# A change to a kernel

A Trainium2 kernel in raw Bass. Each change is traced through the code before it is run; then its result is given, and at the end why.

## The inputs

From the reference program:

~~~python
kernel_name = 'mk_flamingo_gated_d1_seqx_r8_ae7b15'
~~~

The reference program's inputs, by name, type and shape:

~~~text
x: float32 [8, 256, 256]
ctx_1024: float32 [8, 1601, 128]
g_xattn: float32 [1]
g_ffn: float32 [1]
L0_xattn_Wq: float32 [256, 2048]
L0_xattn_Wk: float32 [128, 2048]
L0_xattn_Wv: float32 [128, 2048]
L0_xattn_Wo: float32 [2048, 256]
L0_xattn_gq: float32 [128]
L0_xattn_gk: float32 [128]
L0_ffn_router_w: float32 [8, 256]
L0_ffn_gate_up_proj: float32 [8, 256, 1024]
L0_ffn_down_proj: float32 [8, 512, 256]
L0_ffn_shared_gate_w: float32 [256, 512]
L0_ffn_shared_up_w: float32 [256, 512]
L0_ffn_shared_down_w: float32 [512, 256]
~~~

## The kernel

This version passes the check below. Parts that the changes do not touch are left out, as marked.

~~~python
from contextlib import ExitStack
import concourse.bass as bass
from concourse import mybir
F32 = mybir.dt.float32
F16 = mybir.dt.float16
BF16 = mybir.dt.bfloat16
I32 = mybir.dt.int32
ALU = mybir.AluOpType
ACT = mybir.ActivationFunctionType
X = mybir.AxisListType.X
ds = bass.ds
P = 128
# ... lines 13 to 17 left out
class Chain:
    def __init__(self, eng, sem, base=0, carrier=None):
        self.eng, self.sem, self.base, self.n, self.carrier = eng, sem, base, 0, carrier
    def __call__(self, ins):
        self.n += 1
        ins.then_inc(self.sem, 1)
        self.eng.wait_ge(self.sem, self.base + self.n)
        if self.carrier is not None:
            self.eng.sem_inc(self.carrier, 1)
def among_first(t, n):
    return type(t) is int and t < n
def flamingo_layer(nc, x, ctx, g_xattn, g_ffn, Wq, Wk, Wv, Wo, gq, gk,
                   router_w, gate_up, down, sh_gate, sh_up, sh_down, out):
    B, SQ, DM = x.shape
    KV, DC = ctx.shape[1], ctx.shape[2]
    D = gq.shape[0]
    H = Wq.shape[1] // D
    QT, KT = SQ // P, DM // P
    NT = B * QT
    FT = KV // P
    LAST = KV - FT * P
    NKT = FT + 1
    NG = (NKT + 1) // 2
# ... lines 41 to 44 left out
    WC = KT * F2 + FTT * DM
    HG = H // 2
    NS = NT + E - 1
    RANKS_AFTER = 2
    FIRST = 10
    assert DC == P and D == P and SQ == 256 and H % 2 == 0
# ... lines 51 to 65 stand in the diff
        def sem(name):
            return top.enter_context(nc.semaphore(name))
        def sb(name, shape, dt, stack=top):
            return stack.enter_context(nc.sbuf_tensor(name, shape, dt))
        x_all = sb("x_all", [P, NT, DM], F32)
        ident = sb("ident", [P, P], F32)
        zeros = sb("zeros", [P, DM], F32)
        before = sb("before", [P, P], BF16)
# ... lines 74 to 80 left out
        ssc = sb("ssc", [P, 3, NKT * H], F32)
# ... lines 82 to 84 left out
        rs_rows = sb("rs_rows", [HG, SQ], F32)
        att = ExitStack()
        wq_hi = sb("wq_hi", [P, KT, INNER], F16, att)
        wq_lo = sb("wq_lo", [P, KT, INNER], F16, att)
        wk_hi = sb("wk_hi", [P, INNER], F16, att)
        wk_lo = sb("wk_lo", [P, INNER], F16, att)
        wkt_hi = sb("wkt_hi", [P, H, P], F16, att)
        wkt_lo = sb("wkt_lo", [P, H, P], F16, att)
        vo_hi = sb("vo_hi", [P, H, DM], F16, att)
        vo_lo = sb("vo_lo", [P, H, DM], F16, att)
# ... lines 95 to 102 stand in the diff
        SP = [[sb(f"sp{u}{t}", [P, KV], F32, att) for t in range(QT)] for u in range(2)]
        RK = [sb(f"rk_bcast{u}", [P, KV], F32, att) for u in range(2)]
        pt_hi = sb("pt_hi", [P, NG, 2, SQ], F16, att)
# ... lines 106 to 114 stand in the diff
        rq = sb("rq", [P, QT, H], F32, att)
        nrq = sb("nrq", [P, QT, H], F32, att)
        mx4 = sb("mx4", [P, QT, 4], F32, att)
        mx = sb("mx", [P, QT], F32, att)
        nbias = sb("nbias", [P, QT], F32, att)
        psum_p = sb("psum_p", [P, 2, QT], F32, att)
        rden = sb("rden", [P, QT], F32, att)
        ot_hi = sb("ot_hi", [P, SQ], F16, att)
        ot_lo = sb("ot_lo", [P, SQ], F16, att)
        att.close()
        ffn = ExitStack()
        xn2 = sb("xn2", [P, NT, DM], F32, ffn)
        xt_hi = sb("xt_hi", [P, NT, KT, P], F16, ffn)
        xt_lo = sb("xt_lo", [P, NT, KT, P], F16, ffn)
        w16 = sb("w16", [P, E + 1, 2, WC], F16, ffn)
# ... lines 130 to 132 left out
        ht_hi = sb("ht_hi", [P, 2, FTT, P], F16, ffn)
        ht_lo = sb("ht_lo", [P, 2, FTT, P], F16, ffn)
        xs_in = sb("xs_in", [P, 2, DM], F32, ffn)
        xs_hi = sb("xs_hi", [P, 2, KT, P], F16, ffn)
        xs_lo = sb("xs_lo", [P, 2, KT, P], F16, ffn)
# ... lines 138 to 140 left out
        rwt_hi = sb("rwt_hi", [P, KT, E], F16, ffn)
        rwt_lo = sb("rwt_lo", [P, KT, E], F16, ffn)
# ... lines 143 to 157 left out
        rk_dram = nc.dram_tensor("keys_inverse_norms", [H, KV], F32).ap()
        w16_dram = nc.dram_tensor("split_weights", [(E + 1) * P, 2 * WC], F16).ap()
# ... lines 160 to 164 left out
        bank = [top.enter_context(nc.psum_tensor(f"bank{i}", [P, 512], F32)) for i in range(8)]
        S_BANK, T_BANK, O_BANK, V_BANK = bank[0:3], bank[3:6], bank[6], bank[7]
        X_BANK = bank[7]
        logit_ps = X_BANK[:, KT * E:(KT + NT) * E]
        rank_ps = X_BANK[:, (KT + NT) * E:(KT + 3 * NT) * E]
        ld = {n: sem("ld_" + n) for n in ("x", "small", "wk", "wv", "wo", "wq")}
        c_done = sem("consts_done")
        w_split, wk_t, wk_ts, wv_t, wv_ts, vo_ps, vo_s = map(sem, (
# ... lines 173 to 186 stand in the diff
        f_small, f_w0, f_w1, f_xn, f_tp, f_thi, f_tlo, f_rt, f_rtc, f_lg, f_lgc, f_sel = map(sem, (
            "f_small", "f_w0", "f_w1", "f_xn", "f_tp", "f_thi", "f_tlo", "f_rt", "f_rtc", "f_lg",
            "f_lgc", "f_sel"))
        f_g, f_gu, f_silu, f_h, f_ht, f_hhi, f_hlo, f_y, f_acc, f_chain = map(sem, (
            "f_g", "f_gu", "f_silu", "f_h", "f_ht", "f_hhi", "f_hlo", "f_y", "f_acc", "f_chain"))
        f_xld, f_yst = [sem("f_xs_loaded0"), sem("f_xs_loaded1")], [sem("f_ys_stored0"), sem("f_ys_stored1")]
        f_gat = [sem(f"f_gathered{n}") for n in range(4)]
        f_onehot, f_rank, f_pos, f_owner, f_xr, f_zero, f_scat, f_xsp, f_xsh, f_xsl, f_done = map(
            sem, ("f_onehot", "f_rank", "f_pos", "f_owner", "f_xr", "f_zero", "f_scattered", "f_xs_ps",
                  "f_xs_hi", "f_xs_lo", "f_done"))
# ... lines 197 to 203 stand in the diff
        POOL_STEPS = 12 + 2 * (12 + 1)
        NEWTON = 3
        gcol_s, vo_h = sem("gcol_ready"), sem("vo_hi_done")
        block = top.enter_context(nc.Block())
        stage_wk = [SP[0][0][:, 0:1024], SP[0][1][:, 0:1024]]
        stage_wv = [SP[1][0][:, 0:1024], SP[1][1][:, 0:1024]]
        stage_wo = [a[:, :, :].rearrange("p h q -> p (h q)").bitcast(F32) for a in (qp_hi, qp_lo)]
        wvt = RK
        four = lambda h: slice((h % 8) * P, (h % 8 + 4) * P)
# ... lines 213 to 216 left out
        def group_parts(g):
            if 2 * g + 1 < FT:
                return [(P, slice(0, 2))]
            return [(KROWS[2 * g + i], slice(i, i + 1)) for i in range(2) if 2 * g + i < NKT]
# ... lines 221 to 235 left out
                chain(pool.tensor_tensor(y, y, t, ALU.mult))
        CONSTS = 9
        @block.sync
        def _(sp):
            def load_ctx(b):
                sp.dma_start(ctx_f[:, 0:FT, :], ctx[ds(b, 1), 0:FT * P, :].rearrange("a (t p) c -> p (a t) c", p=P)
# ... lines 242 to 247 stand in the diff
            sp.dma_start(gcol[:, 1:2], gk.rearrange("(d a) -> d a", a=1)).then_inc(ld["small"], 16)
            sp.dma_start(gates[:, 0:1], g_xattn.rearrange("(a b) -> a b", a=1).broadcast_to([P, 1])).then_inc(ld["small"], 16)
            sp.dma_start(gates[:, 1:2], g_ffn.rearrange("(a b) -> a b", a=1).broadcast_to([P, 1])).then_inc(ld["small"], 16)
            sp.dma_start(x_all[:, :, :], x.rearrange("b (t p) m -> p (b t) m", p=P)).then_inc(ld["x"], 16)
            for k in range(2):
                sp.dma_start(stage_wv[k], Wv[:, k * 1024:(k + 1) * 1024]).then_inc(ld["wv"], 16)
# ... lines 254 to 257 left out
            for k in range(KT):
                for s in range(2):
                    n = 2 * k + s
                    buf = (stage_wk + stage_wv)[n]
                    if n == 0:
                        sp.wait_ge(wk_t, 4)
# ... lines 264 to 269 stand in the diff
            def load_rk(b, h, u):
                sp.wait_ge(s_scd, (b * H if among_first(h, 2) else b * H + h - 1) * 8 + 16)
                sp.dma_start(RK[u][:, :], rk_dram[ds(h, 1), :].broadcast_to([P, KV])).then_inc(rk_ld[u], 16)
            def batch_loads(b, last=False):
                sp.wait_ge(rkt_c, 4 * b + 5)
                sp.dma_start(rk_dram, rkt[:, :]).then_inc(rk_stored, 16)
                sp.wait_ge(rk_stored, 16 * b + 16)
                for h in range(2):
                    load_rk(b, h, h)
                if not last:
                    sp.wait_ge(ctx_free, b + 1)
                    load_ctx(b + 1)
# ... lines 282 to 287 stand in the diff
            w16_rows = w16_dram.rearrange("(e p) c -> p e c", p=P)
            sp.wait_ge(s_acc, B * H + 1)
            sp.dma_start(rw, router_w).then_inc(f_small, 16)
            sp.wait_ge(w_stored, 16 * (E + 1) * CHUNKS)
            sp.dma_start(w16[:, E, :, :].rearrange("p s c -> p (s c)"), w16_rows[:, E, :]).then_inc(f_w0, 16)
# ... lines 293 to 316 left out
        def _(pool):
            pool.memset(ident[:, :], 0.0).then_inc(c_done, 1)
            pool.wait_ge(c_done, 1)
            pool.affine_select(out=ident[:, :], in_=ident[:, :], compare_op=ALU.not_equal, fill=1.0, base=0,
# ... lines 321 to 325 left out
            for k in range(2):
                cols = slice(k * 1024, (k + 1) * 1024)
                pool.wait_ge(w_hi_s, k + 1)
                pool.tensor_tensor(wk_lo[:, cols], stage_wk[k], wk_hi[:, cols], ALU.subtract).then_inc(w_split, 1)
# ... lines 330 to 338 left out
            for i in range(4):
                k, cols = i // 2, slice(i % 2 * 1024, (i % 2 + 1) * 1024)
                pool.wait_ge(w_hi_s, i + 3)
                pool.tensor_tensor(wq_lo[:, k, cols], (stage_wk + stage_wv)[i], wq_hi[:, k, cols], ALU.subtract
# ... lines 343 to 345 left out
            w_16 = flat[:, CHUNK:2 * CHUNK].bitcast(F16).rearrange("p (s c) -> p s c", s=2)
            assert E % B == 0 and KT * F2 % CHUNK == 0 and CHUNK % DM == 0
            def split_weights(e, gate, up, down_w, n):
                for c in range(CHUNKS):
# ... lines 350 to 363 left out
                    pool.sem_inc(paced_pool, 1)
                    pool.tensor_copy(w_16[:, 0, :], w_f).then_inc(w_chain, 1)
                    pool.wait_ge(w_chain, (n + c) * 2 + 1)
                    pool.tensor_tensor(w_16[:, 1, :], w_f, w_16[:, 0, :], ALU.subtract).then_inc(w_chain, 1)
# ... lines 368 to 371 left out
            with pool.Fori(0, B) as b:
                chain = Chain(pool, pool_chain, b * POOL_STEPS, carrier=paced_pool)
                v, y, w = ssc[:, 0, :], ssc[:, 1, :], ssc[:, 2, :]
                pool.wait_ge(rk_guess, b + 1)
                pool.sem_inc(paced_pool, 1)
                newton(pool, chain, v, y, w)
                pool.sem_inc(rk_ready, 1)
                v, y, w = rs3[:, 0, :], rs3[:, 1, :], rs3[:, 2, :]
                for g in range(2):
                    heads = slice(g * HG, (g + 1) * HG)
                    pool.wait_ge(rq_guess, 2 * b + g + 1)
                    pool.sem_inc(paced_pool, 1)
# ... lines 384 to 405 left out
        def _(pe):
            pe.wait_ge(c_done, 2)
            pe.wait_ge(ld["wk"], 32)
            for h in range(0, H, 4):
                for i in range(4):
                    m = pe.transpose(bank[h // 4][:, i * P:(i + 1) * P],
                                     stage_wk[h // 8][:, (h % 8 + i) * P:(h % 8 + i + 1) * P], ident[:, :])
                m.then_inc(wk_t, 1)
            pe.wait_ge(ld["wv"], 32)
            for h in range(0, H, 4):
                pe.wait_ge(wk_ts, h // 4 + 1)
                for i in range(4):
                    m = pe.transpose(bank[h // 4][:, i * P:(i + 1) * P],
                                     stage_wv[h // 8][:, (h % 8 + i) * P:(h % 8 + i + 1) * P], ident[:, :])
# ... lines 420 to 431 left out
            for b in range(B):
# ... lines 433 to 435 left out
                for k in range(KT):
                    for t in range(QT):
                        m = pe.transpose(bank[5 + 2 * (b % 2)][:, k * SQ + t * P:k * SQ + (t + 1) * P],
                                         xn[:, (b * QT + t) % 4, k * P:(k + 1) * P], ident[:, :])
                m.then_inc(xt_ps, 1)
            pe.wait_ge(c_done, CONSTS)
# ... lines 442 to 458 stand in the diff
                    cols = ds(t * P, r)
# ... lines 460 to 466 stand in the diff
                    last_head()
# ... lines 468 to 475 stand in the diff
                    pe.wait_ge(q_lo_s, b * H + h + 1)
                    for k in range(KT):
                        cols = slice(k * SQ, (k + 1) * SQ)
                        m = splits3(pe, bank[u][:, 0:SQ],
                                    (wq_hi[:, k, ds(h * P, P)], wq_lo[:, k, ds(h * P, P)]),
# ... lines 481 to 483 left out
                def q_sums(h):
                    pe.wait_ge(q_sq_s, b * H + h + 1)
                    pe.sem_inc(paced_pe, 1)
                    if h == HG:
                        pe.wait_ge(rq_sum, 2 * b + 1)
                    pe.matmul(bank[6][0:HG, 0:SQ], one_col[:, HG - 1 - h % HG:2 * HG - 1 - h % HG], q_sq[:, h % 4, :],
                              start=(h % HG == 0), stop=(h % HG == HG - 1)).then_inc(rq_ps, 1)
                def q_sums_t(g, ps):
                    pe.wait_ge(rq_sum, 2 * b + g + 1)
                    pe.sem_inc(paced_pe, 1)
                    for t in range(QT):
                        m = pe.transpose(ps[:, t * HG:(t + 1) * HG], rs_rows[:, t * P:(t + 1) * P], ident[0:HG, 0:HG])
                    m.then_inc(rq_t, 1)
                def qp_mm(h, u):
                    pe.wait_ge(q_lo_s, b * H + h + 5)
                    pe.wait_ge(qp_lo_s, b * H + h + 1)
                    if h == HG + 1:
                        q_sums_t(0, bank[5][:, SQ:])
                    splits3(pe, bank[4 + u % 2][:, 0:SQ], (wkt_hi[:, ds(h, 1), :], wkt_lo[:, ds(h, 1), :]),
                            (q_hi[:, u, :], q_lo[:, u, :])).then_inc(qp_ps, 1)
                def rk_rows(c):
# ... lines 505 to 507 left out
                    pe.wait_ge(rkt_c, 4 * b + c + 1)
                    pe.sem_inc(paced_pe, 1)
                    for t in range(4 * c, min(4 * c + 4, NKT)):
                        r, o = KROWS[t], (t - 4 * c) * P
                        m = pe.transpose(bank[7][0:H, o:o + r], ssc[0:r, 1, t * H:(t + 1) * H], ident[0:r, 0:r])
                    m.then_inc(rkt_tp, 1)
                for u in range(2):
                    pe.wait_ge(kn_sq, (b + 1) * NKT * 4 + u + 1)
                    q_mm(u, u)
                pe.wait_ge(kn_sq, (b + 1) * NKT * 4 + 4)
                pe.wait_ge(s_ol, b * H + 1)
                pe.sem_inc(paced_pe, 1)
# ... lines 520 to 533 left out
                def score(h, k):
                    n8 = (b * H + h) * 8
                    t, (c0, cn) = k // 4, CH[k % 4]
                    last = {0: -2, 1: -1, 2: -3}.get(k, k - 3)
                    pe.wait_ge(s_scd, n8 + last + 17)
                    q0 = (qp_hi[:, ds(h, 1), t * P:(t + 1) * P], qp_lo[:, ds(h, 1), t * P:(t + 1) * P])
                    splits3(pe, S_BANK[SCORE_BANK[k]][:, 0:cn], q0,
                            (ctxt_hi[:, c0:c0 + cn], ctxt_lo[:, c0:c0 + cn])).then_inc(s_sc, 1)
                def tr(h, u, g):
# ... lines 543 to 545 left out
                    last = {0: -1, 1: -3, 2: -2}.get(g, g - 3)
                    pe.wait_ge(s_lo, n * 7 + last + 8)
                    for s in range(2):
                        t = 2 * g + s
                        if t < NKT:
                            r = KROWS[t]
                            for q in range(QT):
                                m = pe.transpose(T_BANK[g % 3][0:r, s * SQ + q * P:s * SQ + (q + 1) * P],
                                                 SP[u][q][:, t * P:t * P + r], ident[:, :])
                    m.then_inc(s_tr, 1)
                def pv(h, g):
                    n = b * H + h
                    pe.wait_ge(s_lo, n * 7 + g + 8)
# ... lines 559 to 564 stand in the diff
                            r = KROWS[t]
                            m = splits3(pe, O_BANK[:, 0:SQ], (ctx_hi[0:r, t, :], ctx_lo[0:r, t, :]),
                                        (pt_hi[0:r, g, s, :], pt_lo[0:r, g, s, :]), start=(t == 0), stop=(t == NKT - 1))
                    m.then_inc(s_pv, 1)
                def vo(h):
                    n = b * H + h
# ... lines 571 to 577 left out
                def head(h, u, more=True, v=True, steps=PE_STEPS):
                    for step in steps.split():
                        kind, i = step[0], int(step[1:] or 0)
                        if kind == "S":
                            score(h + 1, i)
                        elif kind == "N" and more:
                            score(h + 2, i)
                        elif kind == "C":
                            tr(h, u, i)
                        elif kind == "D":
# ... lines 588 to 595 stand in the diff
                        q_sums_t(1, bank[6])
                for k in range(AHEAD):
                    score(1, k)
                head(0, 0, v=False)
                with pe.Fori(0, H // 2 - 2) as j:
                    head(2 * j + 1, 1)
# ... lines 602 to 604 left out
                head(H - 1, 1, steps=PE_LAST)
                if last:
# ... lines 607 to 611 left out
            batch(B - 1, last=True)
            pe.wait_ge(s_acc, B * H + 1)
            pe.wait_ge(f_small, 16)
            for k in range(KT):
                m = pe.transpose(X_BANK[:, k * E:(k + 1) * E], rw[:, k * P:(k + 1) * P], ident[0:E, 0:E])
            m.then_inc(f_rt, 1)
            for g in range(NT // 2):
                pe.wait_ge(f_xn, 2 * g + 2)
                pe.wait_ge(f_tlo, g + 1)
                for i in range(2):
                    for k in range(KT):
                        m = pe.transpose(bank[g % 4][:, (i * KT + k) * P:(i * KT + k + 1) * P],
                                         xn2[:, 2 * g + i, k * P:(k + 1) * P], ident[:, :])
# ... lines 625 to 644 left out
            def gate_or_up(kind, half, e, i, t, u):
# ... lines 646 to 651 left out
                for k in range(KT):
                    lhs = ((xt_hi[:, ds(t, 1), k, :], xt_lo[:, ds(t, 1), k, :]) if kind == "shared" else
                           (xs_hi[:, u, k, :], xs_lo[:, u, k, :]))
                    m = splits3(pe, bank[2 * half + u][:, :], lhs,
                                weights(kind, e, slice(k * F2 + half * FF, k * F2 + (half + 1) * FF)),
                                start=(k == 0), stop=(k == KT - 1))
                m.then_inc(f_gu if half else f_g, 1)
            def mid_t(i, u):
                pe.wait_ge(f_h, i + 3)
                pe.wait_ge(f_hlo, i + 1)
                for f in range(FTT):
                    m = pe.transpose(bank[4 + u][:, f * P:(f + 1) * P], hmid[:, u, f * P:(f + 1) * P], ident[:, :])
                m.then_inc(f_ht, 1)
            def down_mm(kind, e, i, u):
                pe.wait_ge(f_hlo, i + 3)
                pe.wait_ge(f_acc, i + 1)
                for f in range(FTT):
                    m = splits3(pe, bank[6][:, 0:DM], (ht_hi[:, u, f, :], ht_lo[:, u, f, :]),
                                weights(kind, e, slice(KT * F2 + f * DM, KT * F2 + (f + 1) * DM)),
                                start=(f == 0), stop=(f == FTT - 1))
                m.then_inc(f_y, 1)
            def sorted_t(t, n, u):
                pe.wait_ge(f_xld[u], 16 * n + 16)
                pe.wait_ge(f_xsl, t + 1)
                for k in range(KT):
                    m = pe.transpose(bank[7][:, k * P:(k + 1) * P], xs_in[:, u, k * P:(k + 1) * P], ident[:, :])
# ... lines 678 to 718 left out
                    tile(kind, i0 + t, first + t, t // 2, (t + p0) % 2, E, E if t + 1 < count else None, t + 2 < count)
            pe.wait_ge(f_w0, 16)
            shared(FIRST, 0, 0, 0)
            pe.wait_ge(f_w1, 16 * E)
            pe.wait_ge(f_owner, 1)
            routed()
# ... lines 725 to 730 stand in the diff
                act.activation(wk_hi[:, k * 1024:(k + 1) * 1024], stage_wk[k], ACT.Copy).then_inc(w_hi_s, 1)
            act.wait_ge(gcol_s, 1)
            for h in range(0, H, 4):
                act.wait_ge(wk_t, h // 4 + 1)
                act.activation(wkt_hi[:, h:h + 4, :].rearrange("p h c -> p (h c)"), bank[h // 4][:, :], ACT.Copy,
                               scale=gcol[:, 2:3]).then_inc(wk_th, 1)
            for h in range(0, H, 4):
                act.wait_ge(wv_t, h // 4 + 1)
                act.activation(wvt[h // 8][:, four(h)], bank[h // 4][:, :], ACT.Copy).then_inc(wv_ts, 1)
            for h in range(0, H, 2):
                act.wait_ge(vo_ps, h // 2 + 1)
                act.activation(vo_hi[:, h:h + 2, :].rearrange("p h m -> p (h m)"), bank[4 + h % 4][:, :], ACT.Copy
                               ).then_inc(vo_h, 1)
            for n in range(4):
                k, s = n // 2, n % 2
                if n == 0:
# ... lines 747 to 761 stand in the diff
                        i = (b * NKT + t) * 4 + g
                        act.wait_ge(kn_sum, i + 1)
                        act.wait_ge(kn_ps, i + 1)
                        act.activation(k_sq[0:r, g, :], bank[g][0:r, :], ACT.Square).then_inc(kn_sq, 1)
# ... lines 766 to 773 stand in the diff
                    act.wait_ge(rq_ps, b * H + h + 1)
                    act.wait_ge(q_ps, b * H + h + 1)
                    act.activation(q_sq[:, u, :], bank[u][:, 0:SQ], ACT.Square).then_inc(q_sq_s, 1)
                    act.activation(q_hi[:, u, :], bank[u][:, 0:SQ], ACT.Copy).then_inc(q_hi_s, 1)
                def qp_evac(h, u):
                    act.wait_ge(qp_ps, b * H + h + 1)
                    act.activation(qp_hi[:, ds(h, 1), :], bank[4 + u % 2][:, 0:SQ], ACT.Copy).then_inc(qp_hi_s, 1)
                def rk_copy(c):
# ... lines 782 to 787 stand in the diff
                    if h + 2 < H:
                        q_evac(h + 2, (h + 2) % 4)
# ... lines 790 to 800 stand in the diff
                    act.activation(SP[u][q][:, :], SP[u][q][:, :], ACT.Exp, bias=nbias[:, q:q + 1],
                                   scale=rq[:, q, ds(h, 1)], accum_out=psum_p[:, u, q:q + 1]).then_inc(s_exp, 1)
                def p_hi(h, g):
                    n = b * H + h
                    act.wait_ge(s_pv, n * NG + g + 1)
                    act.wait_ge(s_tr, n * NG + g + 1)
                    for r, w in group_parts(g):
                        m = act.activation(pt_hi[0:r, g, w, :], T_BANK[g % 3][0:r, :].rearrange(
                            "p (s q) -> p s q", s=2)[:, w, :], ACT.Copy)
                    m.then_inc(s_hi, 1)
                def head(h, u, steps=ACT_STEPS):
                    for step in steps.split():
                        kind, i = step[0], int(step[1:] or 0)
                        if kind == "H":
# ... lines 815 to 822 stand in the diff
                            act.wait_ge(s_vo, n + 1)
                            act.activation(ot_hi[:, :], O_BANK[:, 0:SQ], ACT.Copy, scale=1.0 / P_SCALE).then_inc(s_oh, 1)
                for q in range(QT):
                    exps(0, 0, q)
                head(0, 0)
                with act.Fori(0, H // 2 - 2) as j:
# ... lines 829 to 834 stand in the diff
                    keys(b + 1)
            with act.Fori(0, B - 1) as b:
                batch(b)
            batch(B - 1, last=True)
            for g in range(NT // 2):
                act.wait_ge(f_tp, g + 1)
                act.activation(xt_hi[:, 2 * g:2 * g + 2, :, :].rearrange("p a k q -> p (a k q)"), bank[g % 4][:, :],
                               ACT.Copy).then_inc(f_thi, 1)
# ... lines 843 to 848 left out
            def h_hi(i, u):
                act.wait_ge(f_ht, i + 1)
                act.wait_ge(f_y, i + 1)
                act.activation(ht_hi[:, u, :, :].rearrange("p f q -> p (f q)"), bank[4 + u][:, :], ACT.Copy
                               ).then_inc(f_hhi, 1)
            def sorted_hi(t, u):
# ... lines 855 to 857 left out
                act.activation(xs_hi[:, u, :, :].rearrange("p k q -> p (k q)"), bank[7][:, 0:DM], ACT.Copy
                               ).then_inc(f_xsh, 1)
            def y_out(i, t, n, u):
# ... lines 861 to 863 left out
                act.activation(ys_out[:, u, :], bank[6][:, 0:DM], ACT.Copy).then_inc(f_acc, 1)
# ... lines 865 to 888 left out
            experts("shared", NT - FIRST, FIRST, FIRST + NS, (FIRST + NS) % 2)
        @block.vector
        def _(dve):
            for s, v in ((s_scd, 16), (s_lo, 7), (s_pv, 7), (s_ol, 1), (s_acc, 1), (rkt_c, 1), (s_vo, 1), (s_exp, 2),
                         (kn_sq, 4), (kn_sum, 4), (q_lo_s, 4), (qp_lo_s, 2), (rq_ps, 4)):
# ... lines 894 to 899 stand in the diff
            for h in range(0, H, 4):
                dve.wait_ge(wk_th, h // 4 + 1)
                flat = lambda a: a[:, h:h + 4, :].rearrange("p h c -> p (h c)")
                dve.scalar_tensor_tensor(out=flat(wkt_lo), in0=bank[h // 4][:, :], scalar=gcol[:, 2:3],
                                         in1=flat(wkt_hi), op0=ALU.mult, op1=ALU.subtract).then_inc(wk_ts, 1)
# ... lines 905 to 914 left out
            for h in range(0, H, 2):
                flat = lambda a: a[:, h:h + 2, :].rearrange("p h m -> p (h m)")
                dve.wait_ge(vo_h, h // 2 + 1)
                dve.tensor_tensor(flat(vo_lo), bank[4 + h % 4][:, :], flat(vo_hi), ALU.subtract).then_inc(vo_s, 1)
            for b in range(B + 1):
                if b < B:
                    if b >= 2:
                        dve.wait_ge(xt_ps, b - 1)
                    for t in range(b * QT, b * QT + QT):
                        dve.tensor_scalar(xn[:, t % 4, :], x_all[:, t, :], mv[:, t, 0:1], ssc[:, 1, t:t + 1],
                                          ALU.subtract, ALU.mult).then_inc(xn_ready, 1)
                if b >= 1:
                    dve.wait_ge(xt_hi_s, b)
                    dve.tensor_tensor(xnt_lo[:, b - 1, :], bank[5 + 2 * ((b - 1) % 2)][:, :], xnt_hi[:, b - 1, :],
# ... lines 929 to 939 stand in the diff
                        i = (b * NKT + t) * 4 + g
                        dve.wait_ge(kn_sq, i + 5)
                        dve.tensor_reduce(ssk[0:r, ds(t, 1), g * 4:(g + 1) * 4], k_sq[0:r, g, :].rearrange(
                            "p (h d) -> p h d", h=4), X, ALU.add).then_inc(kn_sum, 1)
                key_sums(0, P)
                if last_head is not None:
                    last_head()
                with dve.Fori(1, FT) as t:
                    key_sums(t, P)
                key_sums(FT, LAST)
                chain = Chain(dve, prep_chain, b * PREP_STEPS)
                dve.wait_ge(kn_sum, (b + 1) * NKT * 4 + 4)
                v, y, w = ssc[:, 0, :], ssc[:, 1, :], ssc[:, 2, :]
                chain(dve.tensor_scalar(v, ssk[:, :, :].rearrange("p t h -> p (t h)"), 1.0 / D, EPS, ALU.mult, ALU.add))
                guess(dve, chain, v, y, w).then_inc(rk_guess, 1)
            def ln_stat(tiles):
                for t in tiles:
                    dve.bn_stats(stats[:, t, :], x_all[:, t, :]).then_inc(ln_stats, 1)
            def ln_aggregate(tiles):
# ... lines 959 to 966 stand in the diff
                def q_sums_rows(g):
                    dve.wait_ge(rq_ps, b * H + (g + 1) * HG + 4)
                    dve.tensor_scalar(rs_rows[:, :], bank[6][0:HG, 0:SQ], 1.0 / D, EPS, ALU.mult, ALU.add
                                      ).then_inc(rq_sum, 1)
                def q_sums_guess(g, ps):
                    dve.wait_ge(rq_t, 2 * b + g + 1)
                    if g:
                        dve.wait_ge(rq_ready, 2 * b + g)
                    dve.sem_inc(paced_dve, 1)
# ... lines 976 to 978 left out
                def q_rest(h, u):
                    dve.wait_ge(q_hi_s, b * H + h + 1)
                    dve.tensor_tensor(q_lo[:, u, :], bank[u][:, 0:SQ], q_hi[:, u, :], ALU.subtract).then_inc(q_lo_s, 1)
                def qp_rest(h, u):
                    dve.wait_ge(qp_hi_s, b * H + h + 1)
                    dve.tensor_tensor(qp_lo[:, ds(h, 1), :], bank[4 + u % 2][:, 0:SQ], qp_hi[:, ds(h, 1), :], ALU.subtract
# ... lines 985 to 991 left out
                for h in range(8, H):
                    if h == HG:
                        q_sums_rows(0)
                    if h + 2 < H:
                        q_rest(h + 2, (h + 2) % 4)
                    if h == HG + 1:
# ... lines 998 to 1014 stand in the diff
                        dve.wait_ge(rk_ld[u], 8 * (n - u) + 16)
                    dve.wait_ge(s_sc, 8 * n + k + 1)
                    dve.sem_inc(paced_dve, 1)
                    dve.tensor_tensor_reduce(SP[u][q][:, c0:c0 + cn], S_BANK[SCORE_BANK[k]][:, 0:cn],
                                             RK[u][:, c0:c0 + cn], 1.0, NEG, ALU.mult, ALU.max,
                                             mx4[:, q, k % 4:k % 4 + 1]).then_inc(s_scd, 1)
# ... lines 1021 to 1025 left out
                def bias(h, q):
                    n = b * H + h
                    dve.wait_ge(s_scd, 8 * n + 4 * q + 4 + 16)
                    dve.wait_ge(s_exp, 2 * n + q + 1)
                    dve.tensor_reduce(mx[:, q:q + 1], mx4[:, q, :], X, ALU.max).then_inc(max_chain, 1)
                    dve.wait_ge(rq_ready, 2 * b + (1 if among_first(h, 1) else 2))
                    dve.wait_ge(max_chain, 2 * n + q + 1)
                    dve.tensor_scalar(nbias[:, q:q + 1], mx[:, q:q + 1], nrq[:, q, ds(h, 1)], LN_P_SCALE,
                                      ALU.mult, ALU.add).then_inc(s_nb, 1)
                def p_rest(h, g):
                    n = b * H + h
                    dve.wait_ge(s_hi, n * NG + g + 1)
                    for r, w in group_parts(g):
                        m = dve.tensor_tensor(pt_lo[0:r, g, w, :], T_BANK[g % 3][0:r, :].rearrange(
                            "p (s q) -> p s q", s=2)[:, w, :], pt_hi[0:r, g, w, :], ALU.subtract)
                    m.then_inc(s_lo, 1)
                def ot_rest(h, u):
                    n = b * H + h
                    dve.wait_ge(s_oh, n + 1)
                    dve.scalar_tensor_tensor(out=ot_lo[:, :], in0=O_BANK[:, 0:SQ], scalar=1.0 / P_SCALE,
                                             in1=ot_hi[:, :], op0=ALU.mult, op1=ALU.subtract).then_inc(s_ol, 1)
                    dve.wait_ge(s_acc, n + 1)
                    dve.reciprocal(rden[:, :], psum_p[:, u, :]).then_inc(den_chain, 1)
                    dve.wait_ge(den_chain, 2 * n + 1)
                    dve.tensor_scalar(rden[:, :], rden[:, :], g1[:, 0:1], None, ALU.mult).then_inc(den_chain, 1)
                def add_head(h):
                    n = b * H + h
                    dve.wait_ge(den_chain, 2 * n + 2)
# ... lines 1054 to 1059 left out
                def head(h, u, more=True, add=True, steps=DVE_STEPS):
                    for step in steps.split():
# ... lines 1062 to 1064 left out
                        elif kind == "N" and more:
                            scaled(h + 2, u, i)
                        elif kind == "M":
                            bias(h + 1, i)
                        elif kind == "L":
                            p_rest(h, i)
                        elif kind == "O":
# ... lines 1072 to 1079 stand in the diff
                        bias(0, k // 4)
                for k in range(AHEAD):
                    scaled(1, 1, k)
                head(0, 0, add=False)
                with dve.Fori(0, H // 2 - 2) as j:
# ... lines 1085 to 1090 stand in the diff
                    add_head(H - 1)
                else:
                    keys(b + 1, lambda: add_head(H - 1))
            with dve.Fori(0, B - 1) as b:
                batch(b)
            batch(B - 1, last=True)
            for sm, v in ((f_tlo, 4), (f_silu, 2), (f_h, 2), (f_hlo, 2), (f_acc, 1), (f_y, 2), (f_xsl, 1)):
                dve.sem_inc(sm, v)
# ... lines 1099 to 1106 left out
            for t in range(NT):
                dve.tensor_scalar(xn2[:, t, :], x_all[:, t, :], mv[:, t, 0:1], ssc[:, 1, t:t + 1],
                                  ALU.subtract, ALU.mult).then_inc(f_xn, 1)
            dve.wait_ge(f_rt, 1)
            chain(dve.tensor_copy(rwt_hi[:, :, :].rearrange("p k e -> p (k e)"), X_BANK[:, 0:KT * E]))
            dve.tensor_tensor(rwt_lo[:, :, :].rearrange("p k e -> p (k e)"), X_BANK[:, 0:KT * E],
                              rwt_hi[:, :, :].rearrange("p k e -> p (k e)"), ALU.subtract).then_inc(f_rtc, 1)
            for g in range(NT // 2):
                flat = lambda a: a[:, 2 * g:2 * g + 2, :, :].rearrange("p a k q -> p (a k q)")
                dve.wait_ge(f_thi, g + 1)
                dve.tensor_tensor(flat(xt_lo), bank[g % 4][:, :], flat(xt_hi), ALU.subtract).then_inc(f_tlo, 1)
# ... lines 1118 to 1121 left out
            def choose(first, last):
                dve.wait_ge(f_lgc, 1)
                for e in range(first, last):
                    chain(dve.tensor_tensor(smax[:, 2, :], logit[:, :, e], smax[:, 0, :], ALU.is_equal))
                    chain(dve.tensor_tensor(onehot[:, :, e], smax[:, 2, :], smax[:, 3, :], ALU.mult))
                    chain(dve.tensor_tensor(smax[:, 3, :], smax[:, 3, :], onehot[:, :, e], ALU.subtract))
                if last == E:
                    dve.tensor_copy(onehot_b[:, :, :], onehot[:, :, :]).then_inc(f_onehot, 1)
            def scale_tokens(first, last):
# ... lines 1131 to 1134 left out
                for t in range(first, last):
                    dve.tensor_scalar(xn2[:, t, :], xn2[:, t, :], smax[:, 1, t:t + 1], None, ALU.mult).then_inc(f_xr, 1)
            def expert_tiles():
# ... lines 1138 to 1147 left out
                chain(dve.tensor_tensor(ecol[:, 3, :], ecol[:, 2, :], ecol[:, 1, :], ALU.subtract))
                chain(dve.tensor_scalar(run[:, 0, :], ecol[:, 3, :], float(P), None, ALU.mult))
            def first_slots(first, last):
                for t in range(first, last):
# ... lines 1152 to 1168 left out
            def routing(t):
                if t == 0:
                    choose(0, E // 2)
                elif t == 1:
                    choose(E // 2, E)
                elif t == 3:
                    expert_tiles()
                elif t == 4:
                    first_slots(1, NT)
                    token_slots()
                elif t == 5:
                    scale_tokens(0, NT)
                elif t == 6:
# ... lines 1182 to 1195 left out
            def h_lo(i, u):
                dve.wait_ge(f_hhi, i + 1)
                dve.tensor_tensor(ht_lo[:, u, :, :].rearrange("p f q -> p (f q)"), bank[4 + u][:, :],
                                  ht_hi[:, u, :, :].rearrange("p f q -> p (f q)"), ALU.subtract).then_inc(f_hlo, 1)
# ... lines 1200 to 1204 left out
            def sorted_lo(t, u):
                dve.wait_ge(f_xsh, t + 1)
                dve.tensor_tensor(xs_lo[:, u, :, :].rearrange("p k q -> p (k q)"), bank[7][:, 0:DM],
                                  xs_hi[:, u, :, :].rearrange("p k q -> p (k q)"), ALU.subtract).then_inc(f_xsl, 1)
# ... lines 1209 to 1216 left out
            def experts(kind, count, first, i0, p0):
# ... lines 1218 to 1221 left out
                if kind == "shared":
                    for t in range(count):
# ... lines 1224 to 1226 left out
                        elif t >= count - 2:
# ... lines 1228 to 1245 left out
def kernel(**inputs):
# ... lines 1247 to 1256 left out
    for i, (shape, dtype) in enumerate(_OUTS):
# ... lines 1258 to 1262 left out
~~~

## The check

Each version is built for the chip and then run in the instruction-level simulator with its race detector on. The run must end, and the outputs must be finite and agree with the reference within bounds. A version can fail by a data race, a semaphore race, a deadlock, NaN or inf, wrong values, a read of memory that it has not written, or a refusal by the build. The simulator fills memory that was never written with NaN and refuses most reads of bytes that still belong to an earlier tile.

## Change 1, to the kernel above

~~~diff
--- before.py
+++ after.py
@@ -51,15 +51,15 @@
     CH = [(0, 401), (401, 400), (801, 400), (1201, 400)]
     assert CH[-1][0] + CH[-1][1] == KV
     SCORE_BANK = [0, 1, 2, 0, 1, 2, 0, 1]
-    CTX_SPLIT = {9: (P, slice(0, FT // 2)), 11: (P, slice(FT // 2, FT)), 13: (LAST, slice(FT, FT + 1))}
+    CTX_PARTS = [(P, slice(0, FT // 2)), (P, slice(FT // 2, FT)), (LAST, slice(FT, FT + 1))]
     AHEAD = 4
     RK_ROWS = {6: 0, 7: 1, 8: 2, 9: 3}
     PE_STEPS = "C0 S4 V C1 D0 C2 S5 S6 D1 C3 D2 C4 S7 D3 C5 D4 N0 N1 C6 D5 N2 D6 N3"
     ACT_STEPS = "H0 H1 H2 X0 H3 H4 H5 H6 X1 O"
     DVE_STEPS = "L0 M0 A L1 T4 L2 T5 T6 L3 L4 T7 M1 L5 N0 L6 N1 N2 N3 O"
-    PE_LAST = "C0 V C1 D0 P0 C2 D1 P1 C3 D2 P2 C4 D3 C5 D4 P3 C6 D5 D6"
-    ACT_LAST = "H0 H1 P0 H2 P1 H3 P2 H4 H5 P3 H6 O"
-    DVE_LAST = "L0 A L1 P0 L2 P1 L3 P2 L4 L5 P3 L6 O"
+    PE_LAST = "C0 V C1 D0 C2 D1 C3 D2 C4 D3 C5 D4 C6 D5 D6"
+    ACT_LAST = "H0 H1 H2 H3 H4 H5 H6 O"
+    DVE_LAST = "L0 A L1 L2 L3 L4 L5 L6 O"
     KROWS = [P] * FT + [LAST]
     top = ExitStack()
     with top:
@@ -95,8 +95,8 @@
         ctx_f = sb("ctx_f", [P, NKT, P], F32, att)
         ctx_hi = sb("ctx_hi", [P, NKT, P], F16, att)
         ctx_lo = sb("ctx_lo", [P, NKT, P], F16, att)
-        ctxt_hi = sb("ctxt_hi", [P, KV], F16, att)
-        ctxt_lo = sb("ctxt_lo", [P, KV], F16, att)
+        ctxt_hi = sb("ctxt_hi", [P, NKT * P], F16, att)
+        ctxt_lo = sb("ctxt_lo", [P, NKT * P], F16, att)
         xn = sb("xn", [P, 4, DM], F32, att)
         xnt_hi = sb("xnt_hi", [P, B, KT * SQ], F16, att)
         xnt_lo = sb("xnt_lo", [P, B, KT * SQ], F16, att)
@@ -106,9 +106,12 @@
         pt_lo = sb("pt_lo", [P, NG, 2, SQ], F16, att)
         qp_hi = sb("qp_hi", [P, H, SQ], F16, att)
         qp_lo = sb("qp_lo", [P, H, SQ], F16, att)
-        q_hi = sb("q_hi", [P, 4, SQ], F16, att)
-        q_lo = sb("q_lo", [P, 4, SQ], F16, att)
-        q_sq = sb("q_sq", [P, 4, SQ], F32, att)
+        qbuf = sb("qbuf", [P, 16 * SQ], F16, att)
+        q_hi = qbuf[:, 0:4 * SQ].rearrange("p (u q) -> p u q", u=4)
+        q_lo = qbuf[:, 4 * SQ:8 * SQ].rearrange("p (u q) -> p u q", u=4)
+        q_sq = qbuf[:, 8 * SQ:16 * SQ].bitcast(F32).rearrange("p (u q) -> p u q", u=4)
+        next_hi = qbuf[:, 0:NKT * P].rearrange("p (t c) -> p t c", t=NKT)
+        next_lo = qbuf[:, NKT * P:2 * NKT * P].rearrange("p (t c) -> p t c", t=NKT)
         k_sq = sb("k_sq", [P, 4, 512], F32, att)
         ssk = sb("ssk", [P, NKT, H], F32, att)
         rkt = sb("rkt", [H, KV], F32, att)
@@ -173,14 +176,15 @@
             "wsplit", "wkt_ps", "wkt_split", "wvt_ps", "wvt_copied", "vo_ps", "vo_split"))
         setup_chain, ln_stats, ln_aggr = map(sem, ("setup_chain", "ln_stats", "ln_aggr"))
         ctx_ld, ctx_free, xn_ready = map(sem, ("ctx_ld", "ctx_free", "xn_ready"))
-        tp_ps, tp_hi, tp_lo = map(sem, ("tp_ps", "tp_hi", "tp_lo"))
+        next_clear, next_hi_s, next_lo_s, ctx_moved = map(sem, (
+            "next_clear", "next_hi_done", "next_lo_done", "ctx_moved"))
+        tp_hi, tp_lo = sem("ctxt_hi_landed"), sem("ctxt_lo_landed")
         kn_ps, kn_sq, kn_sum = map(sem, ("kn_ps", "kn_sq", "kn_sum"))
         q_ps, q_hi_s, q_lo_s, qp_ps, qp_hi_s, qp_lo_s, rq_ps = map(sem, (
             "q_ps", "q_hi_s", "q_lo_s", "qp_ps", "qp_hi_s", "qp_lo_s", "rq_ps"))
         rk_ready, rkt_tp, rk_stored, rq_ready = map(sem, ("rk_ready", "rkt_tp", "rk_stored", "rq_ready"))
         rk_ld = [sem("rk_loaded0"), sem("rk_loaded1")]
-        prep_chain, max_chain, den_chain, ctx_split = map(sem, (
-            "prep_chain", "max_chain", "den_chain", "ctx_hi_done"))
+        prep_chain, max_chain, den_chain = map(sem, ("prep_chain", "max_chain", "den_chain"))
         s_sc, s_scd, s_nb, s_exp, s_tr, s_hi, s_lo, s_pv, s_oh, s_ol, s_vo, s_acc = map(sem, (
             "score_ps", "score_used", "bias_ready", "exp_done", "pt_ps", "pt_hi_done",
             "pt_lo_done", "pv_done", "ot_hi_done", "ot_lo_done", "vo_done", "head_added"))
@@ -197,7 +201,7 @@
         st = sem("stored")
         w_loaded, w_chain, w_stored = map(sem, ("w_loaded", "w_chain", "w_stored"))
         paced_dve, paced_pe, paced_pool = sem("paced_dve"), sem("paced_pe"), sem("paced_pool")
-        w_hi_s, gate_s, q_sq_s, rkt_c, ctx_lo_s = map(sem, ("w_hi_done", "gate_tanh", "q_squared", "rkt_copied", "ctx_lo_done"))
+        w_hi_s, gate_s, q_sq_s, rkt_c = map(sem, ("w_hi_done", "gate_tanh", "q_squared", "rkt_copied"))
         rk_guess, rq_guess, rq_sum, rq_t, pool_chain, xt_ps, xt_hi_s, xt_lo_s, wk_th = map(sem, (
             "rk_guess", "rq_guess", "rq_sum", "rq_transposed", "pool_chain", "xt_ps", "xt_hi_s", "xt_lo_s", "wkt_hi_done"))
         PREP_STEPS = 2 + 2 * 2
@@ -242,6 +246,15 @@
                              ).then_inc(ctx_ld, 16)
                 sp.dma_start(ctx_f[0:LAST, FT, :], ctx[ds(b, 1), FT * P:KV, :].rearrange("a p c -> p (a c)")
                              ).then_inc(ctx_ld, 16)
+            def ctx_transposed(n):
+                sp.wait_ge(next_lo_s, 3 * n + 3)
+                sp.dma_start_transpose(ctxt_hi[:, :].rearrange("p (t k) -> p t k", t=NKT),
+                                       qbuf[:, 0:NKT * P]).then_inc(tp_hi, 16)
+                sp.dma_start_transpose(ctxt_lo[:, :].rearrange("p (t k) -> p t k", t=NKT),
+                                       qbuf[:, NKT * P:2 * NKT * P]).then_inc(tp_lo, 16)
+            def ctx_keys_move(n):
+                sp.dma_start(ctx_hi[:, :, :], next_hi).then_inc(ctx_moved, 16)
+                sp.dma_start(ctx_lo[:, :, :], next_lo).then_inc(ctx_moved, 16)
             for k in range(2):
                 sp.dma_start(stage_wk[k], Wk[:, k * 1024:(k + 1) * 1024]).then_inc(ld["wk"], 16)
             sp.dma_start(gcol[:, 0:1], gq.rearrange("(d a) -> d a", a=1)).then_inc(ld["small"], 16)
@@ -264,6 +277,8 @@
                         sp.wait_ge(w_split, 2)
                         sp.wait_ge(wv_t, 4)
                     sp.dma_start(buf, Wq[k * P:(k + 1) * P, s * 1024:(s + 1) * 1024]).then_inc(ld["wq"], 16)
+            ctx_transposed(0)
+            ctx_keys_move(0)
             sp.wait_ge(c_done, CONSTS)
             with sp.Fori(0, NS) as j:
                 sp.dma_start(xs_dram[ds(j * P, P), :], zeros[:, :]).then_inc(f_zero, 16)
@@ -282,6 +297,11 @@
                 with sp.Fori(1, H // 2) as j:
                     for u in range(2):
                         load_rk(b, 2 * j + u, u)
+                if not last:
+                    sp.wait_ge(s_sc, (b + 1) * H * 8)
+                    ctx_transposed(b + 1)
+                    sp.wait_ge(s_pv, (b + 1) * H * NG + 7)
+                    ctx_keys_move(b + 1)
             with sp.Fori(0, B - 1) as b:
                 batch_loads(b)
             batch_loads(B - 1, last=True)
@@ -442,17 +462,6 @@
             pe.wait_ge(vo_s, H // 2)
             pe.wait_ge(xt_lo_s, B)
             pe.wait_ge(w_split, 6)
-            def ctx_t(b, c):
-                if c == 0:
-                    pe.wait_ge(ctx_ld, b * 32 + 32)
-                    pe.wait_ge(s_scd, b * H * 8 + 16)
-                elif c == 3:
-                    pe.wait_ge(tp_lo, b * 4 + 1)
-                for t in range(4 * c, min(4 * c + 4, NKT)):
-                    r = KROWS[t]
-                    m = pe.transpose(bank[c % 3][:, (t - 4 * c) * P:(t - 4 * c) * P + r], ctx_f[0:r, t, :],
-                                     ident[0:r, 0:r])
-                m.then_inc(tp_ps, 1)
             def key_tile(b, t, r):
                 for g in range(4):
                     pe.wait_ge(kn_sq, (b * NKT + t) * 4 + g + 1)
@@ -460,7 +469,9 @@
                     splits3(pe, bank[g][0:r, :], (ctxt_hi[:, cols], ctxt_lo[:, cols]),
                             (wk_hi[:, g * 512:(g + 1) * 512], wk_lo[:, g * 512:(g + 1) * 512])).then_inc(kn_ps, 1)
             def keys(b, last_head=None):
-                pe.wait_ge(tp_lo, b * 4 + 4)
+                pe.wait_ge(s_scd, b * H * 8 + 16)
+                pe.wait_ge(tp_hi, b * 16 + 16)
+                pe.wait_ge(tp_lo, b * 16 + 16)
                 pe.sem_inc(paced_pe, 1)
                 key_tile(b, 0, P)
                 if last_head is not None:
@@ -468,8 +479,6 @@
                 with pe.Fori(1, FT) as t:
                     key_tile(b, t, P)
                 key_tile(b, FT, LAST)
-            for c in range(4):
-                ctx_t(0, c)
             keys(0)
             def batch(b, last=False):
                 def q_mm(h, u):
@@ -559,6 +568,7 @@
                     if g == 0:
                         pe.wait_ge(s_ol, n + 1)
                         pe.wait_ge(rq_guess, 2 * b + 2)
+                        pe.wait_ge(ctx_moved, 32 * b + 32)
                     for s in range(2):
                         t = 2 * g + s
                         if t < NKT:
@@ -588,8 +598,6 @@
                             pv(h, i)
                         elif kind == "V" and v:
                             vo(h - 1)
-                        elif kind == "P" and not last:
-                            ctx_t(b + 1, i)
                 for k in range(8):
                     score(0, k)
                     if k == 1:
@@ -725,6 +733,10 @@
             shared(NT - FIRST, FIRST, FIRST + NS, (FIRST + NS) % 2)
         @block.scalar
         def _(act):
+            def next_ctx_hi(n):
+                act.wait_ge(ctx_ld, n * 32 + 32)
+                for r, w in CTX_PARTS:
+                    act.activation(next_hi[0:r, w, :], ctx_f[0:r, w, :], ACT.Copy).then_inc(next_hi_s, 1)
             for k in range(2):
                 if k == 0:
                     act.wait_ge(ld["wk"], 32)
@@ -747,15 +759,13 @@
                     act.wait_ge(ld["wq"], 64)
                 act.activation(wq_hi[:, k, s * 1024:(s + 1) * 1024], (stage_wk + stage_wv)[n], ACT.Copy
                                ).then_inc(w_hi_s, 1)
+            act.wait_ge(next_clear, 1)
+            next_ctx_hi(0)
             for b in range(B):
                 act.wait_ge(xt_ps, b + 1)
                 act.activation(xnt_hi[:, b, :], bank[5 + 2 * (b % 2)][:, :], ACT.Copy).then_inc(xt_hi_s, 1)
             act.wait_ge(ld["small"], 64)
             act.activation(gates[:, 2:4], gates[:, 0:2], ACT.Tanh).then_inc(gate_s, 1)
-            def ctx_t_hi(b, c):
-                c1 = min(KV, (c + 1) * 512)
-                act.wait_ge(tp_ps, b * 4 + c + 1)
-                act.activation(ctxt_hi[:, c * 512:c1], bank[c % 3][:, 0:c1 - c * 512], ACT.Copy).then_inc(tp_hi, 1)
             def keys(b):
                 def squares(t, r):
                     for g in range(4):
@@ -766,8 +776,6 @@
                 with act.Fori(0, FT) as t:
                     squares(t, P)
                 squares(FT, LAST)
-            for c in range(4):
-                ctx_t_hi(0, c)
             keys(0)
             def batch(b, last=False):
                 def q_evac(h, u):
@@ -782,6 +790,7 @@
                     c1 = min(KV, (c + 1) * 512)
                     act.wait_ge(rkt_tp, 4 * b + c + 1)
                     act.activation(rkt[:, c * 512:c1], bank[7][0:H, 0:c1 - c * 512], ACT.Copy).then_inc(rkt_c, 1)
+                act.wait_ge(ctx_moved, 32 * b + 32)
                 q_evac(0, 0)
                 q_evac(1, 1)
                 for h in range(H):
@@ -790,11 +799,6 @@
                     qp_evac(h, h % 4)
                     if h in RK_ROWS:
                         rk_copy(RK_ROWS[h])
-                    if h in CTX_SPLIT:
-                        r, w = CTX_SPLIT[h]
-                        act.wait_ge(ctx_ld, b * 32 + 32)
-                        act.wait_ge(s_pv, b * (H * NG) + NG)
-                        act.activation(ctx_hi[0:r, w, :], ctx_f[0:r, w, :], ACT.Copy).then_inc(ctx_split, 1)
                 def exps(h, u, q):
                     act.wait_ge(rq_ready, 2 * b + (1 if among_first(h, 1) else 2))
                     act.wait_ge(s_nb, (b * H + h) * 2 + q + 1)
@@ -815,8 +819,6 @@
                             p_hi(h, i)
                         elif kind == "X":
                             exps(h + 1, 1 - u, i)
-                        elif kind == "P" and not last:
-                            ctx_t_hi(b + 1, i)
                         elif kind == "O":
                             n = b * H + h
                             act.wait_ge(s_pv, n * NG + 2 * NG)
@@ -829,6 +831,9 @@
                     head(2 * j + 1, 1)
                     head(2 * j + 2, 0)
                 head(H - 3, 1)
+                if not last:
+                    act.wait_ge(rq_ps, b * H + H + 4)
+                    next_ctx_hi(b + 1)
                 head(H - 2, 0)
                 head(H - 1, 1, steps=ACT_LAST)
                 if not last:
@@ -894,6 +899,7 @@
                 dve.sem_inc(s, v)
             setup = Chain(dve, setup_chain)
             setup(dve.memset(ssk[:, :, :], 1.0))
+            dve.memset(qbuf[:, 0:2 * NKT * P], 0.0).then_inc(next_clear, 1)
             dve.wait_ge(ld["small"], 64)
             dve.tensor_tensor(gcol[:, 2:3], gcol[:, 0:1], gcol[:, 1:2], ALU.mult).then_inc(gcol_s, 1)
             dve.wait_ge(gcol_s, 1)
@@ -929,11 +935,11 @@
                                       ALU.subtract).then_inc(xt_lo_s, 1)
             dve.wait_ge(gate_s, 1)
             setup(dve.tensor_scalar(g1[:, :], gates[:, 2:3], P_SCALE, None, ALU.mult))
-            def ctx_t_lo(b, c):
-                c1 = min(KV, (c + 1) * 512)
-                dve.wait_ge(tp_hi, b * 4 + c + 1)
-                dve.tensor_tensor(ctxt_lo[:, c * 512:c1], bank[c % 3][:, 0:c1 - c * 512], ctxt_hi[:, c * 512:c1],
-                                  ALU.subtract).then_inc(tp_lo, 1)
+            def next_ctx_lo(n):
+                for i, (r, w) in enumerate(CTX_PARTS):
+                    dve.wait_ge(next_hi_s, 3 * n + i + 1)
+                    dve.tensor_tensor(next_lo[0:r, w, :], ctx_f[0:r, w, :], next_hi[0:r, w, :], ALU.subtract
+                                      ).then_inc(next_lo_s, 1)
             def keys(b, last_head=None):
                 def key_sums(t, r):
                     for g in range(4):
@@ -959,8 +965,9 @@
                 for t in tiles:
                     dve.wait_ge(ln_stats, NT + t + 1)
                     dve.bn_aggr(mv[:, t, :], stats[:, t, :]).then_inc(ln_aggr, 1)
-            for c in range(4):
-                ctx_t_lo(0, c)
+            next_ctx_lo(0)
+            dve.wait_ge(next_lo_s, 3)
+            dve.sem_inc(ctx_free, 1)
             keys(0)
             def batch(b, last=False):
                 chain = Chain(dve, prep_chain, b * PREP_STEPS + 2)
@@ -998,17 +1005,10 @@
                         dve.wait_ge(qp_hi_s, b * H + h + 1)
                         q_sums_guess(0, bank[5][:, SQ:])
                     qp_rest(h, h % 4)
-                    if h in CTX_SPLIT:
-                        r, w = CTX_SPLIT[h]
-                        dve.wait_ge(ctx_split, b * 3 + list(CTX_SPLIT).index(h) + 1)
-                        dve.tensor_tensor(ctx_lo[0:r, w, :], ctx_f[0:r, w, :], ctx_hi[0:r, w, :], ALU.subtract
-                                          ).then_inc(ctx_lo_s, 1)
                     if last:
                         ln_stat(range(2 * (h - 8), min(2 * (h - 7), NT - QT)))
                 if last:
                     ln_aggregate(range(NT - QT))
-                dve.wait_ge(ctx_lo_s, b * 3 + 3)
-                dve.sem_inc(ctx_free, 1)
                 def scaled(h, u, k):
                     n, q, (c0, cn) = b * H + h, k // 4, CH[k % 4]
                     if k == 0:
@@ -1072,8 +1072,6 @@
                             ot_rest(h, u)
                         elif kind == "A" and add:
                             add_head(h - 1)
-                        elif kind == "P" and not last:
-                            ctx_t_lo(b + 1, i)
                 for k in range(2, 8):
                     scaled(0, 0, k)
                     if k % 4 == 3:
@@ -1085,6 +1083,10 @@
                     head(2 * j + 1, 1)
                     head(2 * j + 2, 0)
                 head(H - 3, 1)
+                if not last:
+                    next_ctx_lo(b + 1)
+                    dve.wait_ge(next_lo_s, 3 * b + 6)
+                    dve.sem_inc(ctx_free, 1)
                 head(H - 2, 0, more=False)
                 head(H - 1, 1, steps=DVE_LAST)
                 if last:
~~~

### Trace

1. Hunks in order.
 - Constants: CTX_SPLIT becomes CTX_PARTS; the P steps leave the three LAST strings.
 - ctxt_hi/lo widen from KV to NKT*P columns.
 - q_hi, q_lo and q_sq become views of one qbuf; next_hi/next_lo alias the same bytes.
 - Semaphores: tp_ps, ctx_split, ctx_lo_s go; next_clear, next_hi_s, next_lo_s, ctx_moved come; tp_hi/tp_lo now count DMAs.
 - Sync: ctx_transposed (two transposing DMAs) and ctx_keys_move (two copies), for batch 0 and at each batch end.
 - PE: ctx_t removed; keys waits s_scd, tp_hi, tp_lo; pv waits ctx_moved.
 - ACT: next_ctx_hi replaces ctx_t_hi and the CTX_SPLIT copies; a ctx_moved wait precedes q_evac.
 - DVE: memset of qbuf, next_ctx_lo, ctx_free moved.

2. Shapes. CH ends at 1201+400, so KV=1601, and SQ=256. FT=12, LAST=65, NKT=13, NG=7, NKT*P=1664. qbuf has 4096 fp16 columns: q_hi 0:1024, q_lo 1024:2048, q_sq 2048:4096 as F32 [4,256]. next_hi is 0:1664, next_lo 1664:3328, which fits. The three old tensors took 2048+2048+4096 = 8192 bytes, and qbuf takes 8192. ctxt grows by 2*126 = 252 bytes in all. The total cannot be formed because allocations are left out.

3. Transposing DMA legality. It is issued from SP (HWDGE), F16, 128 partitions, SBUF destination, as the Trainium skill's DMA page requires. The output [P,13,128] pairs with the input [128,1664]: column t*128+k of ctxt at partition c is next[k,t,c], the layout that key_tile's `cols = ds(t * P, r)` needs. The 32-byte rule: the offset 1664*2 = 3328 is 104*32. The base of qbuf follows SP and RK, each 6404 bytes, which is not a multiple of 32, so alignment depends on the allocator's padding. No printed line settles it. Two transposes on one SP stream are not the two-stream corruption that page warns of.

4. Setup, n=0. DVE memsets qbuf[0:3328] and increments next_clear. ACT waits `next_clear, 1` and `ctx_ld` 32, then writes three parts. DVE waits next_hi_s 1, 2, 3 and writes next_lo. Parts cover tiles 0-5, 6-11, and 12 on 65 rows. Rows 65-127 of tile 12 are zero from the memset, so the transpose reads no unwritten bytes. SP waits next_lo_s 3; DVE's third part is behind ACT's third, so both halves are complete.

5. Can setup deadlock? ACT reaches next_ctx_hi(0) before its xt loop, needing only next_clear and ctx_ld. load_ctx(0) is not visible, but everything from the wq loop to load_rk is printed without it, so it lies in the omitted SP lines before that loop. DVE waits xt_hi_s, which ACT supplies next, and gate_s, then reaches next_ctx_lo(0). SP blocks at `next_lo_s` with the wq loads issued; nothing in the printed setup needs a later SP transfer. The chain ends.

6. PE keys(0). The removed ctx_t held waits on ctx_ld, s_scd and tp_lo. ctxt is now covered by tp_hi 16 and tp_lo 16, each from one DMA. s_scd is preset to 16. Banks 0-3 from setup are behind the vo_s wait.

7. May qbuf be overwritten by q while DMAs still read it? ACT waits ctx_moved 32*b+32 (two copies, 32 per batch), then q_ps. q_ps follows PE's keys, which waited for both transposes. q_lo by DVE follows q_hi_s. All four reads are ordered before the overwrite.

8. The other direction: next_ctx_hi(b+1) after head(H-3). q_hi/q_lo readers are qp_mm; ACT's qp_evac waited qp_ps for every h to H-1. q_sq readers are q_sums; `rq_ps, b * H + H + 4` is the preset 4 plus H. DVE's q_hi reads precede q_lo_s, which qp_mm waits. DVE's next_lo writes follow next_hi_s, hence all of this.

9. ctx_f. After batch 0's split DVE waits next_lo_s 3 and raises ctx_free to 1; SP waits `ctx_free, b + 1` = 1 and loads ctx(1). In batch 0 ACT waits ctx_ld 64, DVE waits next_lo_s 6, and ctx_free becomes 2, met by batch_loads(1). A middle batch b gives b+1 likewise; the last batch skips all of it.

10. Overwriting ctxt at the batch end: SP waits s_sc (b+1)*H*8, unpreset and incremented eight per head by matmuls, so every score is complete. Overwriting ctx_hi/lo: s_pv is preset to 7 and gains 7 per head, so (b+1)*H*7+7 means every pv is done. The next pv waits ctx_moved 32(b+1)+32.

11. Cycle at the batch end? DVE, after head(H-3), waits next_hi_s. ACT gets there after its O, which needs D6 on PE; D6 needs s_lo from DVE's L6, earlier in that DVE head. ctx_ld comes from SP before its Fori of load_rk, so SP is not stuck behind s_sc first. SP's s_sc wait needs head(H-2)'s S steps, with RK loads already issued. PE keys(b+1) then waits for the transposes, after D6 of H-1, while the copies wait only for that same D6. No cycle.

12. Banks in keys(b+1): s_scd (b+1)*H*8+16 frees banks 0-2. Bank 3 is a T bank; its last DVE read increments s_lo, and each pv waits `s_lo, n * 7 + g + 8`. The removed P steps leave nothing else unguarded.

13. Stale rows in later batches. Rows 65-127 of tile 12 then hold q data: next_hi's columns 1536:1664 lie in q_lo, next_lo's 3200:3328 in q_sq as F32 halves. Low halves read as fp16 can form NaN patterns, and DMAs carry them into ctxt_lo columns 1601:1664 and ctx_lo rows 65-127 of tile 12. Does anything compute on them? score ends at column 1601, key_tile(FT) uses 65 columns, and pv takes `ctx_lo[0:r, t, :]` with r=65. No arithmetic touches them. Whether a DMA moving such bits would be flagged cannot be told from the page.

14. Values: hi is fp16 of ctx and lo the exact remainder rounded, as before; transposing moves bits only. Semaphores rise by one.

15. Forecast: a pass is expected. The riskiest accesses are the writes of next_hi and next_lo over q_hi/q_lo/q_sq, closed by `act.wait_ge(rq_ps, b * H + H + 4)` with the qp_ps waits before it. The remaining risks are a refusal on transpose alignment or form, and NaN patterns in the padding moved by DMA.

Verdict before the run: it passes the check (chance of passing: 70 in 100).

### Result

The version produced NaN or inf.

~~~text
NonfiniteError: qbuf has 124 nan elements, 0.058218149038461536%
~~~

## Trying a fix

Step 13 found it. The message's 0.0582% makes 124 NaN in 128 * 1664 elements, one half of `qbuf`: the padding of `next_lo` over `q_sq`. Padding in `next_hi` overlays finite fp16 `q_lo`. A repair can clear tile 12 of `next_lo` before each later split.

~~~diff
--- before.py
+++ after.py
@@ -1085,4 +1085,7 @@
                 head(H - 3, 1)
                 if not last:
+                    dve.wait_ge(next_hi_s, 3 * b + 4)
+                    dve.memset(next_lo[:, FT, :], 0.0).then_inc(next_clear, 1)
+                    dve.wait_ge(next_clear, b + 2)
                     next_ctx_lo(b + 1)
                     dve.wait_ge(next_lo_s, 3 * b + 6)
~~~

The wait on `next_hi_s` places the memset after ACT's `rq_ps` wait, so no reader of `q_sq` is left. The wait for b + 2 counts the setup memset and one per batch, and keeps the split's rows behind the clear. No new cycle arises, because the same `next_hi_s` count was already awaited. The remaining risk is a race or wrong value in the later batches that the stop hid. Chance of passing: 80 in 100.

The patched version passed the check.

The pass confirms that clearing tile 12 of `next_lo` before each later split cures the fault for the check; it shows nothing of a chip, where the patched version was not run. "one half of `qbuf`" is false: 1664 of its 4096 columns, one of the two staged views. The patch clears bytes that no computation reads or that the split rewrites after the clear, so by the code it changes no output and only quiets the check. The wait on `next_clear` stands before all three parts, though only the third writes tile 12.

## Why change 1 failed

The rule is inferred from the message and the pass: a NaN in a DMA's source fails this check, even in padding. Before the change, `ctx_t` read only `ctx_f[0:r, t, :]`, and `q_sq` had its own tensor. By the code a chip's result loses nothing: `score` stops at column 1601, `key_tile` uses 65 columns, `pv` takes `[0:r, t, :]`.

On a chip. Only the checker objects to this; by the code and the pages no harm to the result on a chip follows (not run).

The trace in hindsight. Step 13 found the exact bytes and left open whether a DMA that moves such bits would be flagged; step 15 kept that as a residual risk. The check's "NaN or inf" need not reach an output: `sp.dma_start_transpose` reads all 128 rows, so its source had to be finite as well. The printed shapes allowed an estimate. 63 rows with 64 low halves each, about one in 32 with an all-ones exponent, give some 126 NaN, so near certainty rather than a possibility.

Step 4's argument from the memset is right for n = 0 only, since the failing version does not repeat it. In step 9 a batch b before the last leaves `ctx_free` at b + 2, as the step's own value of 2 for batch 0 shows; "gives b+1" is one short if it means that count, and the wait for b + 1 is met either way.

To carry over. When a buffer becomes an alias of data in a wider dtype and a whole-tile DMA reads it, check what the rows outside the written part hold on the second trip, and treat a NaN bit pattern in the DMA's source as a failure of this check even if nothing uses it.
